# A change to a kernel

A Trainium2 kernel in raw Bass. Each change is traced through the code before it is run; then its result is given, and at the end why.

## The inputs

From the reference program:

~~~python
kernel_name = 'mk_perceiver_d1_seqx_r4_73dd31'
~~~

The reference program's inputs, by name, type and shape:

~~~text
x: float32 [1, 128, 512]
ctx_2048: float32 [1, 12544, 512]
mask_BxS2_ff1: float32 [1, 12544]
L0_xattn_Wq: float32 [512, 512]
L0_xattn_bq: float32 [512]
L0_xattn_Wk: float32 [512, 512]
L0_xattn_bk: float32 [512]
L0_xattn_Wv: float32 [512, 512]
L0_xattn_bv: float32 [512]
L0_xattn_Wqf: float32 [64, 32]
L0_xattn_Wkf: float32 [64, 32]
L0_xattn_Wo: float32 [512, 512]
L0_xattn_bo: float32 [512]
L0_attn_w_qkv: float32 [1536, 512]
L0_attn_w_swiglu: float32 [4096, 512]
L0_attn_w_out: float32 [512, 2048]
L0_ffn_w_router: float32 [2, 512]
L0_ffn_w_fc: float32 [2, 2048, 512]
L0_ffn_w_proj: float32 [2, 512, 2048]
~~~

## The kernel

This version passes the check below. Parts that the changes do not touch are left out, as marked.

~~~python
import concourse.bass as bass
from concourse import mybir
from contextlib import ExitStack
P = 128
D = 512
KC = D // P
NH = 16
HD = D // NH
FD = 64
NF = NH * FD
S_CTX = 12544
HALF = 256
# ... lines 13 to 17 left out
NT = S_CTX // P
GRP = P // HD
GF = GRP * FD
NPAIR = NF // P
PAIR = 2 * HD
JOBS = 4
# ... lines 24 to 26 left out
DEN_EPS = 1e-8
# ... lines 28 to 43 left out
SUM = 3
# ... lines 45 to 51 left out
def perceiver_kernel(nc, x_in, ctx_in, mask_in, wq_in, bq_in, wk_in, bk_in, wv_in, bv_in, bdq_in, bdk_in,
                     bo_in, wo_in, wr_in, stream_in, ident_in, tri_in, out):
    f32, f32r = mybir.dt.float32, mybir.dt.float32r
    ALU, ACT, AX = mybir.AluOpType, mybir.ActivationFunctionType, mybir.AxisListType
    ctx = ExitStack()
    with ctx:
        def sb(name, shape, dt=f32, where=ctx):
            return where.enter_context(nc.sbuf_tensor(name, shape, dt))
        def sem(name):
            return ctx.enter_context(nc.semaphore(name))
# ... lines 62 to 66 left out
        ident = sb("ident", [P, P])
        mask = sb("mask", [P, NT])
        bias_cols = sb("bias_cols", [P, 2 * KC])
        qf_T = sb("qf_T", [P, NPAIR, P])
        ksum_acc = sb("ksum_acc", [P, NF])
        hid_T2 = [ksum_acc[:, i * D:(i + 1) * D].rearrange("p (k t) -> p k t", k=KC) for i in range(2)]
        stat = sb("stat", [P, 32])
# ... lines 74 to 82 stand in the diff
        phase = ExitStack()
        wk_hi = sb("wk_hi", [P, KC, KC, P], f32r, phase)
        wk_lo = sb("wk_lo", [P, KC, KC, P], f32r, phase)
# ... lines 86 to 91 left out
        keys_2 = sb("keys_2", [P, 2, NPAIR, CHUNK], f32r, phase)
        fb = sb("fb", [P, 2, 2, P], f32, phase)
        kf = sb("kf", [P, 2, NPAIR, P], f32, phase)
        kf_2 = sb("kf_2", [P, 2, NPAIR, 2, P], f32r, phase)
        v_2 = sb("v_2", [P, 2, NPAIR, 2, PAIR], f32r, phase)
        phase.close()
        scope = ExitStack()
        kv_parts = sb("kv_parts", [P, NPAIR, 2, P], f32, scope)
# ... lines 100 to 113 stand in the diff
        eq = sb("eq", [P, D])
        w_hi = [sb("w_hi0", [P, KC, D], f32r)]
        gate = sb("gate", [P, 2, D])
        hid = sb("hid", [P, 2, D])
        w_hi.append(sb("w_hi1", [P, KC, D], f32r))
        w_o = sb("w_o", [P, KC, SUM + 1 + D])
# ... lines 120 to 127 left out
        raw_slot(8)
        w_hi += [sb("w_hi3", [P, KC, D], f32r), sb("w_hi4", [P, KC, D], f32r)]
        raw_slot(9)
# ... lines 131 to 140 stand in the diff
                return w_o[:, :, SUM + 1:]
            r = slot_of(g)
            if r < SLOTS_EARLY:
# ... lines 144 to 149 left out
        wexp = kv_parts[:, 0:2, :, :].rearrange("p j x f -> p (j x f)")
        wval = kv_parts[:, 2:4, :, :].rearrange("p j x f -> p (j x f)")
        rcum = kv_parts[:, 4:6, :, :].rearrange("p j x f -> p (j x f)")
# ... lines 153 to 158 left out
        z0 = staged(3 * KC * D, D)
        z0_T = staged(3 * KC * D + D, D).rearrange("p (k t) -> p k t", k=KC)
        q_T = staged(3 * KC * D + 2 * D, D).rearrange("p (k t) -> p k t", k=KC)
# ... lines 162 to 172 stand in the diff
        k_ps, v_ps = [k_bank[:, :], v_bank[:, :]], [kv_bank[1], kv_bank[2]]
        turn_ps = [kv_bank[3], f_ps[1]]
        o_ps = [v_bank, kv_bank[1]]
# ... lines 176 to 182 stand in the diff
        ident_loaded = sem("ident_loaded")
        wk_loaded = [sem(f"wk_loaded{i}") for i in range(3)]
        ctxa_loaded = [sem("ctxa_loaded0"), sem("ctxa_loaded1")]
# ... lines 186 to 193 left out
        tail_small_loaded = sem("tail_small_loaded")
# ... lines 195 to 199 left out
        consts_set = sem("consts_set")
# ... lines 201 to 231 left out
        fsum_ready = sem("fsum_ready")
        kf_ready = sem("kf_ready")
        kf_hi_ready = sem("kf_hi_ready")
        kf_lo_ready = sem("kf_lo_ready")
        ksum_added = sem("ksum_added")
# ... lines 237 to 249 stand in the diff
        actT_ready = sem("actT_ready")
        o_done = sem("o_done")
        squares_ready = sem("squares_ready")
# ... lines 253 to 280 left out
        wk_parts = [slice(0, 1), slice(1, 2), slice(2, 4)]
        ctx0_parts = [(ctx_raw, slice(0, 2), 0), (ctx_raw, slice(2, 4), 0), (ctx_raw_b, slice(0, 2), HALF),
                      (ctx_raw_b, slice(2, 4), HALF)]
# ... lines 284 to 291 left out
        def low_half(eng, g, h):
            eng.wait_ge(w_hi_ready, 2 * SPLIT.index(g) + h + 1)
            ks = slice(2 * h, 2 * h + 2)
            return eng.tensor_tensor(low(g)[:, ks, :], raw(g)[:, ks, :], high(g)[:, ks, :].bitcast(f32),
                                     ALU.subtract)
        block = ctx.enter_context(nc.Block())
        @block.sync
        def _(sp):
# ... lines 300 to 307 left out
            sp.dma_start(ident[:, :], ident_in).then_inc(ident_loaded, 16)
# ... lines 309 to 326 left out
            sp.dma_start(sum_src[0].rearrange("p (k n) -> p k n", k=KC), wo_in).then_inc(sums_loaded, 16)
            sp.dma_start(sum_src[1].rearrange("p (h f) -> p h f", h=2),
                         stream_in[2 * GD[-1]:2 * GD[-1] + 2, :, :].rearrange("h p f -> p h f")).then_inc(sums_loaded, 16)
# ... lines 330 to 336 stand in the diff
            def load_group(g):
                sp.dma_start(raw(g).rearrange("p (h k) n -> p h (k n)", h=2),
                             stream_in[2 * g:2 * g + 2, :, :].rearrange("h p f -> p h f")).then_inc(slot_loaded[slot_of(g)], 16)
            sp.wait_ge(v_done, NT)
            sp.dma_start(w_o[:, :, SUM + 1:], wo_in).then_inc(wo_loaded, 16)
            sp.wait_ge(f_done, JOBS * NT)
            load_group(4)
            load_group(5)
            sp.wait_ge(kv_done, NT + 1)
            sp.wait_ge(ksumT_done, 1)
# ... lines 347 to 349 left out
            for h in range(2):
                sp.dma_start(w_o[:, 2 * h:2 * h + 2, SUM + 1:],
# ... lines 352 to 357 left out
            for b in range(2):
                cols = slice(b * D // 2, (b + 1) * D // 2)
                sp.wait_ge(out_ready, b + 1)
                sp.dma_start(out[0, :, cols], hid[:, 0, cols]).then_inc(out_stored, 16)
            sp.wait_ge(out_stored, 32)
# ... lines 363 to 369 stand in the diff
                pool.wait_ge(var_ready, n)
                pool.tensor_tensor(stat[:, col:col + m], stat[:, col:col + m],
                                   half[:, 0:1].to_broadcast([P, m]), ALU.pow).then_inc(rstd_ready, 1)
            def split_ctx_low(g, s, t, raw=ctx_raw):
                pool.wait_ge(ctx_hi_ready, g - TILES + 1)
                cols = slice(t * P, (t + 1) * P)
                pool.tensor_tensor(ctx_lo[:, s, :, cols], raw[:, :, t % 2 * P:(t % 2 + 1) * P],
# ... lines 377 to 383 stand in the diff
            def period(c, s, splits=TILES):
                n = TILES * c
                for t in range(TILES):
# ... lines 387 to 393 stand in the diff
                               wv_hi[:, KC // 2:KC, :].bitcast(f32), ALU.subtract).then_inc(wv_lo_ready, 1)
            for t in range(TILES):
                split_ctx_low(TILES + t, 1, t, (ctx_raw, ctx_raw_b)[t // 2])
            for t in range(TILES):
                split_ctx_low(2 * TILES + t, 0, t)
                add_features(t, t, first=t == 0)
            with pool.Fori(1, LAST - 3, 2) as c:
                period(c, 1)
                period(c + 1, 0)
            period(LAST - 3, 1)
# ... lines 404 to 420 stand in the diff
            for i in range(2):
                pool.wait_ge(squares_ready, i + 1)
                pool.tensor_tensor(stat[:, 10 + i:11 + i], stat[:, 10 + i:11 + i], rms_eps[:, :], ALU.add)\
# ... lines 424 to 427 left out
            pool.wait_ge(act_ready, 6)
            pool.tensor_scalar(stat[:, 17:18], stat[:, 8:9], 1.0, None, ALU.add).then_inc(z1_scale_ready, 1)
            pool.wait_ge(z1_scale_ready, 1)
            pool.tensor_scalar(x1[:, :], x1[:, :], stat[:, 17:18], stat[:, 16:17], ALU.mult, ALU.subtract)\
# ... lines 432 to 434 left out
        def _(act):
            for i in range(3):
                act.dma_start(wk_raw[:, wk_parts[i], :, :], wk_in[:, wk_parts[i], :, :]).then_inc(wk_loaded[i], 16)
            act.wait_ge(consts_set, 1)
            act.activation(stat[:, 31:32], half[:, :], ACT.Copy)
# ... lines 440 to 442 left out
            def split_tile_high(s, t, raw=ctx_raw):
                act.activation(ctx_hi[:, s, :, t * P:(t + 1) * P], raw[:, :, t % 2 * P:(t % 2 + 1) * P], ACT.Copy)\
                   .then_inc(ctx_hi_ready, 1)
            def keys_high(c, s, m, src, n):
                act.wait_ge(k_done, KC * c + m + 1)
                for h in range(2):
                    rows = slice(PAIR * h, PAIR * (h + 1))
                    act.activation(keys_2[rows, s, 2 * m + h, 0:n], src[rows, 0:n], ACT.Identity,
                                   bias=bias_cols[rows, KC + m:KC + m + 1]).then_inc(k_hi_ready, 1)
            def values_high(n, t, first, bank=v_bank):
                act.wait_ge(v_done, n + 1)
                if not first:
                    act.wait_ge(kv_done, n - 1)
                act.activation(v_2[:, t % 2, :, 0, :], bank[:, :].rearrange("p (j e) -> p j e", e=PAIR),
                               ACT.Copy).then_inc(v_hi_ready, 1)
            def features_share(n, i, first):
                job = JOBS * n + i
                act.wait_ge(f_done, job + 1)
                if not (first and i < 2):
                    act.wait_ge(fsum_ready, job - 1)
                act.activation(fb[:, i % 2, :, :], f_ps[i % 2][:, :].rearrange("p (j x f) -> p j x f", j=2, x=2)
                               [:, :, 1, :], ACT.Copy).then_inc(fb_ready, 1)
            def features_high(n, t):
                act.wait_ge(kf_ready, n + 1)
                act.activation(kf_2[:, t % 2, :, 0, :], kf[:, t % 2, :, :], ACT.Copy).then_inc(kf_hi_ready, 1)
            def features_high_half(t, b):
                act.wait_ge(kf_ready, NT - 1 if t == 0 else NT + b)
                js = slice(b * NPAIR // 2, (b + 1) * NPAIR // 2)
                act.activation(kf_2[:, t, js, 0, :], kf[:, t, js, :], ACT.Copy).then_inc(kf_hi_ready, 1)
            def tile(n, t, first=False, keys=(), splits=()):
                for i in range(2):
                    features_share(n, i, first and t == 0)
                if not (first and t == 0):
                    features_high(n - 1, t - 1)
                values_high(n, t, first)
# ... lines 478 to 483 left out
            def tile_before_last(n, t):
                features_high(n - 1, 1)
                for i in range(JOBS):
                    features_share(n, i, False)
                values_high(n, t, False)
            def tile_last(n, t):
# ... lines 490 to 495 left out
                values_high(n, t, False, k_bank)
                for b in range(2):
                    features_high_half(1, b)
            def qkv_high(i):
                g, k = BEFORE[i // KC], i % KC
                act.activation(high(g)[:, k, :], raw(g)[:, k, :], ACT.Copy).then_inc(qkv_hi_ready, 1)
            def period(c, s, splits=TILES, keys=CHUNK, pieces=0):
                n = TILES * c
                for t in range(TILES):
                    tile(n + t, t, keys=((c + 1, 1 - s, t, k_bank, keys),),
# ... lines 506 to 508 left out
            def split_wk_high(i):
                act.wait_ge(wk_loaded[i], 16)
                act.activation(wk_hi[:, wk_parts[i], :, :], wk_raw[:, wk_parts[i], :, :], ACT.Copy).then_inc(wk_hi_ready, 1)
            def split_ctx0_high(i):
                raw, ks, at = ctx0_parts[i]
                act.activation(ctx_hi[:, 0, ks, at:at + HALF], raw[:, ks, :], ACT.Copy).then_inc(ctx0_hi_ready, 1)
# ... lines 515 to 524 left out
            act.activation(bd[:, 0, :], bdk, ACT.Copy).then_inc(bd_hi_ready, 1)
            act.wait_ge(bias_loaded, 32)
            for m in range(KC):
                keys_high(0, 0, m, k_first[m], CHUNK)
                if m == 0:
                    act.wait_ge(wv_loaded, 16)
                    act.activation(wv_hi[:, :, :], wv_raw, ACT.Copy).then_inc(wv_hi_ready, 1)
# ... lines 532 to 538 left out
            for t in range(TILES):
                tile(t, t, first=t < 2, keys=((1, 1, t, k_bank, CHUNK),), splits=((4 + t // 2, 0, t),))
# ... lines 541 to 556 left out
            def weight_half(g, h):
                ks = slice(2 * h, 2 * h + 2)
                act.activation(high(g)[:, ks, :], raw(g)[:, ks, :], ACT.Copy).then_inc(w_hi_ready, 1)
            tile_before_last(NT - 2, 0)
            act.wait_ge(v_done, TILES * LAST)
# ... lines 562 to 583 stand in the diff
            for b in range(2):
                act.wait_ge(actT_done, b + 1)
                act.activation(act_T[:, 2 * b:2 * b + 2, :], turn_ps[b][:, 0:2 * P].rearrange("p (k t) -> p k t", k=2),
                               ACT.Copy).then_inc(actT_ready, 1)
            weight_high(GG[1])
            def turned_high(n):
                for b in range(2):
                    act.wait_ge(actT_done, 2 * n - 1 + b)
                    act.activation(act_hi[:, 2 * b:2 * b + 2, :], turn_ps[b][:, 0:2 * P].rearrange("p (k t) -> p k t", k=2),
                                   ACT.Copy).then_inc(act_hi_ready, 1)
            turned_high(2)
            act.wait_ge(kv_done, NT + 1)
            weight_high(GU[1])
            act.wait_ge(tail_small_loaded, 16 * 4)
            act.activation(wr_2[:, :, 0:2], w_router[:, :, :], ACT.Copy).then_inc(wr_hi_ready, 1)
            act.wait_ge(group_used, GK + 1)
            act.activation(eq[:, :], k_ps[1], ACT.Square, scale=D ** -0.5, accum_out=stat[:, 10:11])\
               .then_inc(squares_ready, 1)
# ... lines 602 to 608 stand in the diff
            act.wait_ge(group_used, GQ + 1)
            act.wait_ge(squares_ready, 1)
            act.activation(eq[:, :], k_ps[0], ACT.Square, scale=D ** -0.5, accum_out=stat[:, 11:12])\
# ... lines 612 to 619 left out
            def hidden_turned(n):
                act.wait_ge(hidT_done, n + 1)
                t = hid_hi[n % 2][:, :, :] if n in DOWNS else hid_T2[n % 2]
                act.activation(t, f_ps[n % 2][:, :].rearrange("p (k t) -> p k t", k=KC), ACT.Copy)\
# ... lines 624 to 640 left out
            def expert_high(n):
# ... lines 642 to 644 left out
                act.activation(gate[:, n % 2, :], k_ps[n % 2], ACT.Copy, scale=0.5)\
# ... lines 646 to 656 left out
        def _(pe):
# ... lines 658 to 661 left out
            def keys_0(m, b, first=False):
                cols = slice(b * HALF, (b + 1) * HALF)
                for k in range(KC):
                    if first and k % 2 == 0:
# ... lines 666 to 670 left out
            def keys(c, s, m, jobs, n=CHUNK, apart=False):
                pe.wait_ge(ctx_lo_ready, TILES * (c - 1) + n // P)
                pe.wait_ge(k_lo_ready, 2 * (KC * c + m))
                for k in range(KC):
                    last = three(k_bank[:, 0:n], wk_hi[:, m, k, :], wk_lo[:, m, k, :],
# ... lines 676 to 684 left out
            def value_step(n, s, t, k, bank=v_bank):
                last = three(bank[:, :], ctx_hi[:, s, k, t * P:(t + 1) * P], ctx_lo[:, s, k, t * P:(t + 1) * P],
# ... lines 687 to 695 left out
            def values_last(n, s, t, jobs):
# ... lines 697 to 699 left out
                for k in range(KC):
                    value_step(n, s, t, k, k_bank if t else v_bank)
                    feature_job(*jobs[k])
            def values_0(jobs):
# ... lines 704 to 710 left out
                for j in range(NPAIR):
                    last = pe.matmul(kv_bank[j // 4][:, (j % 4) * P:(j % 4 + 1) * P], bdq[:, (j % 2) * P:(j % 2 + 1) * P],
# ... lines 713 to 717 left out
            def feature_job(c, s, n, t, i, first=False):
                if t == 0:
                    pe.wait_ge(k_lo_ready, 2 * (KC * c + i + 1))
                if not (first and t == 0 and i < 2):
                    pe.wait_ge(fsum_ready, JOBS * n + i - 1)
                for j in (2 * i, 2 * i + 1):
                    last = pe.matmul(f_ps[i % 2][:, (j % 2) * 2 * P:(j % 2 + 1) * 2 * P],
# ... lines 725 to 727 left out
            def key_values(n, t, first=False):
                pe.wait_ge(v_lo_ready, n + 1)
                pe.wait_ge(kf_lo_ready, n + 1)
                for j in range(NPAIR):
                    last = key_value(j, t, first and j % 2 == 0, False)
                last.then_inc(kv_done, 1)
            def key_value(j, t, start, stop):
                return pe.matmul(kv_ps[:, j, :, :].rearrange("p x f -> p (x f)"),
# ... lines 736 to 746 stand in the diff
                    jobs = [(0, 0, t, t, i, True) for i in range(JOBS)]
                    if t == 0:
                        values_0(jobs)
# ... lines 750 to 755 left out
                    if t > 0:
                        key_values(t - 1, t + 1, first=t == 1)
            def period(c, s, n_keys=CHUNK):
                n = TILES * c
                for t in range(TILES):
                    jobs = [(c, s, n + t, t, i) for i in range(JOBS)]
# ... lines 762 to 764 left out
            def period_last(c, s):
                n = TILES * c
                for t in range(LAST_TILES):
# ... lines 768 to 792 stand in the diff
                              start=True, stop=True)
            def transposes(ps, src):
                for k in range(KC):
                    last = pe.transpose(ps[:, k * P:(k + 1) * P], src[:, k * P:(k + 1) * P], ident[:, :])
# ... lines 797 to 820 left out
            full = slice(0, D)
# ... lines 822 to 825 left out
            def turn_half(n, b, src):
                pe.wait_ge(act_ready, 2 * n - 1 + b)
                for k in (2 * b, 2 * b + 1):
                    last = pe.transpose(turn_ps[b][:, k % 2 * P:(k % 2 + 1) * P], src[:, k * P:(k + 1) * P], ident[:, :])
# ... lines 830 to 845 left out
            def two_halves(outs, x, w, done, ready, between, n, src):
                with_sum, rest = slice(SUM, SUM + 1 + D // 2), slice(SUM + 1 + D // 2, SUM + 1 + D)
# ... lines 848 to 857 left out
                product(outs[0][:, 0:1 + D // 2], with_sum, 3).then_inc(done[0], 1)
                for k in range(between is not None, KC - 1):
# ... lines 860 to 866 stand in the diff
                    pe.wait_ge(wk_lo_ready, m + 1)
                keys_0(m, 0, m == 0)
            for m in range(KC):
                keys_0(m, 1, m == 0)
                if m == 0:
                    pe.wait_ge(ident_loaded, 16)
                    pe.wait_ge(z0_ready, 2)
                    transposes(f_ps[0], z0).then_inc(z0T_done, 1)
            pe.wait_ge(z0T_ready, 1)
            pe.wait_ge(wq_loaded, 32)
            for m in range(KC):
                for k in range(KC):
                    last = pe.matmul(f_ps[1][:, m * P:(m + 1) * P], wq[:, k, m * P:(m + 1) * P],
# ... lines 880 to 885 left out
                period(c + 1, 0)
            period(LAST - 3, 1)
# ... lines 888 to 928 stand in the diff
            def key_sum(b):
                pe.wait_ge(expk_ready, b + 1)
                pe.matmul(key_sum_ps[b], tri[:, :], wexp[:, halves[b]], start=True, stop=True).then_inc(cum_done, 1)
            pe.wait_ge(tail_small_loaded, 16 * 4)
# ... lines 933 to 940 left out
            def weighted_sum(b):
                pe.wait_ge(wval_ready, b + 1)
                pe.matmul(sum_ps[b], tri[:, :], wval[:, halves[b]], start=True, stop=True).then_inc(cum_done, 1)
            for b, cols in enumerate(halves):
# ... lines 945 to 950 left out
            for _ in range(2):
                pe.matmul(kv_bank[3][:, 0:D // 2], ident[:, :], x_sb[:, 0:D // 2], start=True, stop=True)
            turn_half(3, 0, att)
            weighted_sum(1)
            def hidden_turn(n):
# ... lines 956 to 960 left out
                transposes(f_ps[n % 2], hid[:, n % 2, :]).then_inc(hidT_done, 1)
            def down_outs(last_one):
                return [(half_ps[b][:, 0:D // 2], halves[b]) for b in range(2)] if last_one else [(wide_ps, full)]
            def hidden_down(n, g, first, last_one):
# ... lines 965 to 967 left out
                for ps, cols in down_outs(last_one):
                    for k in range(KC):
                        last = pe.matmul(ps, hid_T2[n % 2][:, k, :], w[:, k, cols], start=(first or last_one) and k == 0,
                                         stop=(last_one or g in WIDE_LAST) and k == KC - 1)
                    if last_one and cols is halves[0]:
                        last.then_inc(half_done, 1)
                last.then_inc(group_used, 1)
            def hidden_down_split(n, g, first, last_one):
# ... lines 976 to 978 left out
                for ps, cols in down_outs(last_one):
                    for x, w, low_w in ((hid_hi, high(g), False), (hid_hi, low(g), True), (hid_lo, high(g), False)):
                        if x is hid_lo:
                            pe.wait_ge(hidT_lo_ready, i + 1)
                        for k in range(KC):
                            if low_w and k % 2 == 0:
                                wait_low(g, k // 2)
                            last = pe.matmul(ps, x[n % 2][:, k, :], w[:, k, cols],
                                             start=(first or last_one) and x is hid_hi and not low_w and k == 0,
                                             stop=(last_one or g in WIDE_LAST) and x is hid_lo and k == KC - 1)
                    if last_one and cols is halves[0]:
# ... lines 990 to 992 left out
            for n in range(nd + 1):
                if n < nd:
# ... lines 995 to 998 left out
                    else:
                        group_turning(GG[0], k_ps[0], 3, att)
# ... lines 1001 to 1033 left out
        def _(dve):
            links = [0]
            def link(ins):
                links[0] += 1
                ins.then_inc(chain, 1)
                dve.wait_ge(chain, links[0])
            def moments_of(src):
                link(dve.bn_stats(stat[:, 0:6], src))
                link(dve.bn_aggr(stat[:, 6:8], stat[:, 0:6]))
                dve.tensor_scalar(stat[:, 8:9], stat[:, 7:8], LN_EPS, None, ALU.add).then_inc(var_ready, 1)
            def normed(n, dst, src, ready):
                dve.wait_ge(rstd_ready, n)
                for cols in halves:
                    dve.tensor_scalar(dst[:, cols], src[:, cols], stat[:, 6:7], stat[:, 8:9],
                                      ALU.subtract, ALU.mult).then_inc(ready, 1)
            def keys_low(c, s, m, src, n):
                for h in range(2):
                    dve.wait_ge(k_hi_ready, 2 * (KC * c + m) + h + 1)
                    rows, other = slice(PAIR * h, PAIR * (h + 1)), slice(PAIR * (1 - h), PAIR * (2 - h))
                    dve.scalar_tensor_tensor(
                        out=keys_2[other, s, 2 * m + h, 0:n], in0=src[rows, 0:n],
                        scalar=bias_cols[rows, KC + m:KC + m + 1],
                        in1=keys_2[rows, s, 2 * m + h, 0:n].bitcast(f32), op0=ALU.add, op1=ALU.subtract)\
                       .then_inc(k_lo_ready, 1)
            def values_low(n, t, bank=v_bank):
                dve.wait_ge(v_hi_ready, n + 1)
                dve.tensor_tensor(v_2[:, t % 2, :, 1, :], bank[:, :].rearrange("p (j e) -> p j e", e=PAIR),
                                  v_2[:, t % 2, :, 0, :].bitcast(f32), ALU.subtract).then_inc(v_lo_ready, 1)
            def features_sum(n, t, i, first):
                if i == 0 and not first:
                    dve.wait_ge(ksum_added, n - 1)
                    dve.wait_ge(kf_lo_ready, n - 1)
                dve.wait_ge(fb_ready, JOBS * n + i + 1)
                dve.tensor_tensor(kf[:, t % 2, 2 * i:2 * i + 2, :],
                                  f_ps[i % 2][:, :].rearrange("p (j x f) -> p j x f", j=2, x=2)[:, :, 0, :],
                                  fb[:, i % 2, :, :], ALU.add).then_inc(fsum_ready, 1)
            def masked_features(n, t):
                dve.wait_ge(fsum_ready, JOBS * n + JOBS)
                dve.tensor_scalar(kf[:, t % 2, :, :], kf[:, t % 2, :, :], 0.0, mask[:, bass.ds(n, 1)], ALU.max,
                                  ALU.mult)\
                   .then_inc(kf_ready, 1)
            def features_low(n, t):
                dve.wait_ge(kf_hi_ready, n + 1)
                dve.tensor_tensor(kf_2[:, t % 2, :, 1, :], kf[:, t % 2, :, :], kf_2[:, t % 2, :, 0, :].bitcast(f32),
                                  ALU.subtract)\
                   .then_inc(kf_lo_ready, 1)
            def features_low_half(t, b):
                js = slice(b * NPAIR // 2, (b + 1) * NPAIR // 2)
                dve.wait_ge(kf_hi_ready, NT - 1 + 2 * t + b)
                dve.tensor_tensor(kf_2[:, t, js, 1, :], kf[:, t, js, :], kf_2[:, t, js, 0, :].bitcast(f32),
                                  ALU.subtract).then_inc(kf_lo_ready, 1)
            def masked_features_last(b):
                js = slice(b * NPAIR // 2, (b + 1) * NPAIR // 2)
                dve.wait_ge(fsum_ready, JOBS * (NT - 1) + 2 * b + 2)
                dve.tensor_scalar(kf[:, 1, js, :], kf[:, 1, js, :], 0.0, mask[:, NT - 1:NT], ALU.max, ALU.mult)\
                   .then_inc(kf_ready, 1)
            def tile(n, t, first=False, keys=()):
                features_sum(n, t, 0, first)
                features_sum(n, t, 1, False)
                if first and t == 0:
# ... lines 1094 to 1097 left out
                for i in range(2, JOBS):
# ... lines 1099 to 1105 left out
            def tile_before_last(n, t):
# ... lines 1107 to 1109 left out
                for i in range(2, JOBS):
# ... lines 1111 to 1113 left out
            def tile_last(n, t):
# ... lines 1115 to 1123 left out
                values_low(n, t, k_bank)
# ... lines 1125 to 1130 left out
            def row_sum(i, k):
                dve.tensor_reduce(row_sums[:, i, k:k + 1], sum_src[i][:, k * D:(k + 1) * D], AX.X, ALU.add)\
                   .then_inc(row_sums_ready, 1)
            def period(c, s, keys=CHUNK, pieces=0, sums=None):
                n = TILES * c
                for t in range(TILES):
# ... lines 1137 to 1141 left out
                    tile(n + t, t, keys=((c + 1, 1 - s, t, k_bank, keys),))
            def queries_out():
                for b in range(2):
                    dve.wait_ge(qf_done, b + 1)
                    dve.tensor_scalar(qf_T[:, 4 * b:4 * b + 4, :], kv_bank[b].rearrange("p (k t) -> p k t", k=4),
# ... lines 1147 to 1172 left out
            dve.tensor_copy(z0_T, f_ps[0][:, :].rearrange("p (k t) -> p k t", k=KC)).then_inc(z0T_ready, 1)
# ... lines 1174 to 1179 left out
            for m in range(KC):
                last = dve.tensor_scalar(q_T[:, m, :], f_ps[1][:, m * P:(m + 1) * P], bias_cols[:, m:m + 1],
                                         None, ALU.add)
# ... lines 1183 to 1185 left out
            for t in range(TILES):
                tile(t, t, first=t < 2, keys=((1, 1, t, k_bank, CHUNK),))
# ... lines 1188 to 1199 left out
            tile_before_last(NT - 2, 0)
            tile_last(NT - 1, 1)
            dve.wait_ge(kv_done, NT)
            dve.tensor_reduce(kv_parts[:, 0:4, 0, :], kv_ps[:, 0:4, :, :].rearrange("p j x f -> p j f x"), AX.X, ALU.add)\
               .then_inc(kv_left[0], 1)
            dve.wait_ge(tail_small_loaded, 16 * 4)
            link(dve.scalar_tensor_tensor(out=x1[:, :], in0=x_sb[:, :], scalar=1.0, in1=bo[:, :], op0=ALU.mult,
                                          op1=ALU.add, accum_out=stat[:, 14:15]))
# ... lines 1208 to 1228 stand in the diff
                                  act_hi[:, 2 * b:2 * b + 2, :].bitcast(f32), ALU.subtract).then_inc(actT_ready, 1)
            def centered(n, ps, waits, col):
                waits[0]()
                link(dve.tensor_scalar(stat[:, col:col + 1], ps[0][:, 0:1], stat[:, 14:15], -1.0 / D, ALU.add, ALU.mult))
                for b, cols in enumerate(halves):
                    if b == 1:
                        waits[1]()
                    dve.scalar_tensor_tensor(out=x1[:, cols], in0=ps[b][:, 1 - b:1 - b + D // 2],
                                             scalar=stat[:, col:col + 1], in1=x1[:, cols], op0=ALU.add, op1=ALU.add)\
                       .then_inc(act_ready, 1)
                    if b == 0:
                        dve.wait_ge(act_ready, 2 * n - 1)
                        dve.bn_stats(moments[:, 0, :], x1[:, cols])
                turned_low(n, 0)
                dve.wait_ge(act_ready, 2 * n)
                links[0] += 1
                dve.bn_stats(moments[:, 1, :], x1[:, halves[1]]).then_inc(chain, 1)
                turned_low(n, 1)
                dve.wait_ge(chain, links[0])
                link(dve.bn_aggr(stat[:, 6:8], moments[:, :, :].rearrange("p b s -> p (b s)")))
            low_pieces(0, 1)
            centered(2, o_ps, [lambda: dve.wait_ge(o_done, 1), lambda: dve.wait_ge(o_done, 2)], 16)
            dve.tensor_scalar(stat[:, 8:9], stat[:, 7:8], LN_EPS, None, ALU.add)
            link(dve.tensor_scalar(stat[:, 9:10], stat[:, 7:8], 1.0 + RMS_EPS, RMS_EPS * LN_EPS, ALU.mult, ALU.add))
            dve.tensor_scalar(rms_eps[:, :], stat[:, 9:10], RMS_EPS, None, ALU.mult).then_inc(var_ready, 1)
# ... lines 1254 to 1259 left out
            def value_product(b, sem_, count):
                cols = halves[b]
                dve.wait_ge(sem_, count)
                dve.scalar_tensor_tensor(out=wval[:, cols], in0=val_ps[b], scalar=stat[:, 9:10], in1=wexp[:, cols],
                                         op0=ALU.mult, op1=ALU.mult).then_inc(wval_ready, 1)
            def gated(b):
                link(dve.tensor_tensor(rcum[:, halves[b]], rcum[:, halves[b]], eq[:, halves[b]], ALU.mult))
            def attended(b):
                dve.wait_ge(cum_done, 3 + b)
                dve.tensor_tensor(att[:, halves[b]], sum_ps[b], rcum[:, halves[b]], ALU.mult).then_inc(act_ready, 1)
            def inverse(b):
                dve.wait_ge(rcum_ready, b + 1)
                link(dve.reciprocal(rcum[:, halves[b]], rcum[:, halves[b]]))
# ... lines 1273 to 1285 left out
            def hidden_low(n):
                dve.wait_ge(hidT_ready, n + 1)
                dve.tensor_tensor(hid_lo[n % 2][:, :, :], f_ps[n % 2][:, :].rearrange("p (k t) -> p k t", k=KC),
# ... lines 1289 to 1291 left out
            for n in range(nd):
# ... lines 1293 to 1295 left out
                link(dve.tensor_tensor(e, k_ps[n % 2], e, ALU.mult))
# ... lines 1297 to 1299 left out
                dve.tensor_tensor(hid[:, n % 2, :], v_ps[n % 2], e, ALU.mult).then_inc(hid_ready, 1)
# ... lines 1301 to 1303 left out
            def wide_added(g, **kw):
                dve.wait_ge(group_used, g + 1)
                link(dve.scalar_tensor_tensor(out=x1[:, :], in0=wide_ps, scalar=1.0, in1=x1[:, :], op0=ALU.mult,
                                              op1=ALU.add, **kw))
# ... lines 1308 to 1310 left out
            dve.tensor_scalar(stat[:, 8:9], stat[:, 7:8], LN_EPS, None, ALU.add).then_inc(var_ready, 1)
# ... lines 1312 to 1314 left out
            dve.tensor_tensor(stat[:, 13:14], stat[:, 8:9], stat[:, 8:9], ALU.mult)
            link(dve.tensor_scalar(logit[:, 0:2], v_ps[0][:, 0:2], stat[:, 8:9], None, ALU.mult))
            link(dve.scalar_tensor_tensor(out=logit[:, 0:2], in0=v_ps[0][:, 2:4], scalar=stat[:, 8:9], in1=logit[:, 0:2],
                                          op0=ALU.mult, op1=ALU.add))
            link(dve.tensor_reduce(logit[:, 2:3], logit[:, 0:2], AX.X, ALU.max))
            dve.tensor_scalar(logit[:, 2:3], logit[:, 2:3], -1.0, None, ALU.mult).then_inc(logit_neg_ready, 1)
            dve.wait_ge(expl_ready, 1)
            link(dve.tensor_reduce(logit[:, 5:6], logit[:, 3:5], AX.X, ALU.add))
            link(dve.reciprocal(logit[:, 5:6], logit[:, 5:6]))
            link(dve.tensor_scalar(logit[:, 3:5], logit[:, 3:5], logit[:, 5:6], stat[:, 13:14], ALU.mult, ALU.mult))
            link(dve.tensor_tensor(logit[:, 6:7], logit[:, 3:4], logit[:, 4:5], ALU.is_ge))
            link(dve.tensor_scalar(logit[:, 7:8], logit[:, 6:7], -1.0, 1.0, ALU.mult, ALU.add))
            link(dve.tensor_tensor(logit[:, 6:8], logit[:, 6:8], logit[:, 3:5], ALU.mult))
            for n in range(2 * nd):
# ... lines 1329 to 1331 left out
                link(dve.tensor_tensor(h, k_ps[n % 2], h, ALU.max))
                dve.scalar_tensor_tensor(out=hid[:, n % 2, :], in0=h, scalar=logit[:, 6 + e:7 + e], in1=h,
                                         op0=ALU.mult, op1=ALU.mult).then_inc(hid_ready, 1)
# ... lines 1335 to 1339 left out
            for b, cols in enumerate(halves):
# ... lines 1341 to 1344 left out
                dve.scalar_tensor_tensor(out=hid[:, 0, cols], in0=half_ps[b][:, 0:D // 2], scalar=stat[:, 18:19],
                                         in1=x1[:, cols], op0=ALU.subtract, op1=ALU.add).then_inc(out_ready, 1)
def kernel(**inputs):
# ... lines 1348 to 1354 left out
    def blocks(w, heads):
        b = np.zeros((HD * heads, FD * heads), w.dtype)
        for h in range(heads):
            b[HD * h:HD * (h + 1), FD * h:FD * (h + 1)] = w.T
# ... lines 1359 to 1397 left out
~~~

## The check

Each version is built for the chip and then run in the instruction-level simulator with its race detector on. The run must end, and the outputs must be finite and agree with the reference within bounds. A version can fail by a data race, a semaphore race, a deadlock, NaN or inf, wrong values, a read of memory that it has not written, or a refusal by the build. The simulator fills memory that was never written with NaN and refuses most reads of bytes that still belong to an earlier tile. The race detector takes semaphore waits and drains, with what follows from them, as order. Queue order serves between TensorE's matmuls and transposes, except in the row-tile case below; on another engine it does not order a compute instruction's write after an earlier compute instruction's read, whatever the distance. It also counts as data races, when nothing orders them, two engines on one PSUM bank and 32-partition quadrant, reads included; two matmuls from different row tiles of one tiling mode into one bank and quadrant; and two Pool instructions in which different Q7 cores both read or both write the same 16 partitions, the cores being counted from each operand's start partition. A wait on an engine's compute instruction covers its earlier compute instructions. Most reads of SBUF or PSUM bytes last written under another tensor's name are refused, padding included.

## Change 1, to the kernel above

~~~diff
--- before.py
+++ after.py
@@ -74,9 +74,7 @@
         moments = sb("moments", [P, 2, 6])
         half = sb("half", [P, 1])
         rms_eps = sb("rms_eps", [P, 1])
-        ones = sb("ones", [P, PAIR])
         row_sums = sb("row_sums", [P, 2, KC])
-        den = sb("den", [P, NH])
         rden = sb("rden", [P, NH])
         logit = sb("logit", [P, 8])
         w_router = sb("w_router", [P, KC, 2])
@@ -100,14 +98,13 @@
         scope.close()
         hid_hi = [sb(f"hid_hi{i}", [P, KC, P], f32r) for i in range(2)]
         hid_lo = [sb(f"hid_lo{i}", [P, KC, P], f32r) for i in range(2)]
-        kv_k = sb("kv_k", [P, NPAIR, PAIR])
-        ksum_k = sb("ksum_k", [P, NPAIR, PAIR])
-        bv = sb("bv", [P, D])
+        read_k = sb("read_k", [P, NPAIR, 2, PAIR])
+        ones_bv = sb("ones_bv", [P, 1 + NPAIR, PAIR])
         bo = sb("bo", [P, D])
         tri = sb("tri", [P, P])
         att = sb("att", [P, D])
         wr_2 = sb("wr_2", [P, KC, 4], f32r)
-        spare = sb("spare", [P, 368 - KC * (SUM + 1)])
+        spare = sb("spare", [P, 368 - PAIR - KC * (SUM + 1)])
         act_hi = sb("act_hi", [P, KC, P], f32r)
         act_lo = sb("act_lo", [P, KC, P], f32r)
         x1 = sb("x1", [P, D])
@@ -131,10 +128,11 @@
         w_hi += [sb(f"w_hi{i}", [P, KC, D], f32r) for i in (5, 6, 7)]
         raw_slot(10)
         halves = [slice(0, D // 2), slice(D // 2, D)]
-        def by_head(a):
-            return a.rearrange("p (h e) -> p h e", e=HD)
         def per_head(a, b):
-            return a[:, b * NH // 2:(b + 1) * NH // 2].unsqueeze(2).to_broadcast([P, NH // 2, HD])
+            return a[:, b * NH // 2:(b + 1) * NH // 2].rearrange("p (j h) -> p j h", h=2).unsqueeze(3)\
+                .to_broadcast([P, NPAIR // 2, 2, HD])
+        def diagonal(b, h):
+            return slice(FD * h, FD * (h + 1)), slice(HD * h, HD * (h + 1)), slice(4 * b, 4 * b + 4)
         act_T = hid[:, 1, :].rearrange("p (k t) -> p k t", k=KC)
         def raw(g):
             if g == GD[-1]:
@@ -162,11 +160,8 @@
         bdq = staged(3 * KC * D + 3 * D, GF)
         bdk = staged(3 * KC * D + 3 * D + GF, P)
         sum_src = [early[:, i * KC * D:(i + 1) * KC * D] for i in range(2)]
-        def bank(name):
-            return ctx.enter_context(nc.psum_tensor(name, [P, 512], f32))
-        k_bank = bank("k_bank")
-        v_bank = bank("v_bank")
-        f_ps = [bank("f_ps0"), bank("f_ps1")]
+        side_ps = ctx.enter_context(nc.psum_tensor("side_ps", [P, NPAIR, 2 * P], f32))
+        v_bank, *f_ps, k_bank = [side_ps[:, 2 * b:2 * b + 2, :].rearrange("p a c -> p (a c)") for b in range(4)]
         kv_ps = ctx.enter_context(nc.psum_tensor("kv_ps", [P, NPAIR, 2, P], f32))
         kv_bank = [kv_ps[:, 2 * b:2 * b + 2, :, :].rearrange("p a b c -> p (a b c)") for b in range(4)]
         k_first = [k_bank, v_bank, kv_bank[2], kv_bank[3]]
@@ -176,7 +171,8 @@
         val_ps = [kv_bank[1][:, 0:D // 2], kv_bank[2][:, 0:D // 2]]
         sum_ps = [f_ps[1][:, 0:D // 2], kv_bank[0][:, 0:D // 2]]
         key_sum_ps = [f_ps[0][:, 0:D // 2], v_bank[:, 0:D // 2]]
-        num_ps, den_ps = kv_bank[0:2], [v_bank[:, :], kv_bank[2]]
+        read_ps = kv_bank[0:2]
+        sum_cols, turn_cols = slice(0, 2 * PAIR), slice(PAIR, PAIR + P)
         wide_ps = kv_bank[0]
         half_ps = [kv_bank[3], kv_bank[1]]
         x_loaded = sem("x_loaded")
@@ -237,13 +233,10 @@
         kv_done = sem("kv_done")
         ksumT_done = sem("ksumT_done")
         kv_left = [sem("kv_left0"), sem("kv_left1")]
-        den_left = sem("den_left")
-        bv_den_ready = sem("bv_den_ready")
         kvT_done = sem("kvT_done")
-        kv_k_ready = [sem("kv_k_ready0"), sem("kv_k_ready1")]
+        kv_k_ready = sem("kv_k_ready")
         kv_zero = sem("kv_zero")
         ksum_ready = sem("ksum_ready")
-        den_done = sem("den_done")
         num_done = sem("num_done")
         act_ready = sem("act_ready")
         actT_done = sem("actT_done")
@@ -330,7 +323,8 @@
             with sp.Fori(4 + NPIECE, NH_CTX) as h:
                 load_half(h)
             sp.wait_ge(k_done, KC * (LAST + 1))
-            sp.dma_start(bv[:, :], bv_in).then_inc(tail_small_loaded, 16)
+            sp.dma_start(ones_bv[:, 1:1 + NPAIR, :], bv_in.rearrange("p (j e) -> p j e", e=PAIR))\
+              .then_inc(tail_small_loaded, 16)
             sp.dma_start(bo[:, :], bo_in).then_inc(tail_small_loaded, 16)
             sp.dma_start(tri[:, :], tri_in).then_inc(tail_small_loaded, 16)
             sp.dma_start(w_router[:, :, :], wr_in).then_inc(tail_small_loaded, 16)
@@ -363,7 +357,6 @@
         @block.gpsimd
         def _(pool):
             pool.memset(half[:, :], -0.5).then_inc(consts_set, 1)
-            pool.memset(ones[:, :], 1.0).then_inc(consts_set, 1)
             pool.memset(ksum_acc[:, :], 0.0).then_inc(consts_set, 1)
             pool.memset(stat[:, 20:21], CUM_EPS).then_inc(consts_set, 1)
             def rstd(n, col, m):
@@ -377,7 +370,7 @@
                                    ctx_hi[:, s, :, cols].bitcast(f32), ALU.subtract).then_inc(ctx_lo_ready, 1)
             def add_features(n, t, first=False):
                 pool.wait_ge(kf_ready, n + 1)
-                pool.wait_ge(consts_set, 3) if first else pool.wait_ge(ksum_added, n)
+                pool.wait_ge(consts_set, 2) if first else pool.wait_ge(ksum_added, n)
                 pool.tensor_tensor(ksum_acc[:, :].rearrange("p (j f) -> p j f", f=P),
                                    ksum_acc[:, :].rearrange("p (j f) -> p j f", f=P), kf[:, t % 2, :, :], ALU.add)\
                     .then_inc(ksum_added, 1)
@@ -387,7 +380,7 @@
                     if t < splits:
                         split_ctx_low(n + 2 * TILES + t, s, t)
                     add_features(n + t, t)
-            pool.wait_ge(consts_set, 3)
+            pool.wait_ge(consts_set, 2)
             rstd(1, 8, 1)
             pool.wait_ge(wv_hi_ready, 1)
             pool.tensor_tensor(wv_lo[:, KC // 2:KC, :], wv_raw[:, KC // 2:KC, :],
@@ -404,17 +397,12 @@
             period(LAST - 2, 0, splits=LAST_TILES)
             period(LAST - 1, 1, splits=0)
             pool.wait_ge(k_done, KC * (LAST + 1))
-            pool.memset(kv_k[:, :, :], 0.0).then_inc(kv_zero, 1)
-            pool.memset(ksum_k[:, :, :], 0.0).then_inc(kv_zero, 1)
+            pool.memset(ones_bv[:, 0, :], 1.0).then_inc(kv_zero, 1)
+            pool.memset(read_k[:, :, :, :], 0.0).then_inc(kv_zero, 1)
             add_features(NT - 2, 0)
             pool.wait_ge(row_sums_ready, 2 * KC)
             pool.wait_ge(v_done, NT)
             pool.tensor_copy(w_o[:, :, SUM], row_sums[:, 0, :]).then_inc(sums_placed, 1)
-            pool.wait_ge(tail_small_loaded, 16 * 4)
-            for b, cols in enumerate(halves):
-                pool.wait_ge(den_left, b + 1)
-                pool.tensor_tensor(by_head(att[:, cols]), by_head(bv[:, cols]), per_head(den, b), ALU.mult)\
-                    .then_inc(bv_den_ready, 1)
             pool.wait_ge(o_done, 2)
             pool.tensor_copy(w_o[:, :, SUM], row_sums[:, 1, :]).then_inc(sums_placed, 1)
             rstd(2, 8, 2)
@@ -562,22 +550,18 @@
             weight_half(GG[0], 0)
             tile_last(NT - 1, 1)
             weight_half(GG[0], 1)
-            act.wait_ge(ksumT_done, 1)
-            act.wait_ge(kv_zero, 2)
-            for h in range(2):
-                rows, cols = slice(FD * h, FD * (h + 1)), slice(HD * h, HD * (h + 1))
-                last = act.activation(ksum_k[rows, :, cols],
-                                      v_bank[rows, :].rearrange("p (j e) -> p j e", e=PAIR)[:, :, cols], ACT.Copy)
-            last.then_inc(ksum_ready, 1)
             act.wait_ge(kv_done, NT + 1)
             for b in (2, 3):
                 act.activation(kv_parts[:, 2 * b:2 * b + 2, :, :], kv_ps[:, 2 * b:2 * b + 2, :, :], ACT.Copy)\
                    .then_inc(kv_left[1], 1)
+            act.wait_ge(kv_zero, 2)
             for b in range(2):
-                act.wait_ge(den_done, b + 1)
-                act.activation(den[:, b * NH // 2:(b + 1) * NH // 2],
-                               den_ps[b][:, 0:D // 2].rearrange("p (h e) -> p h e", e=HD)[:, :, 0], ACT.Copy)\
-                   .then_inc(den_left, 1)
+                act.wait_ge(kvT_done, b + 1)
+                for h in (1, 0):
+                    rows, cols, js = diagonal(b, h)
+                    if h == 0:
+                        act.wait_ge(kv_k_ready, 2 * b + 1)
+                    act.activation(read_k[rows, js, 1, cols], side_ps[rows, js, cols], ACT.Copy).then_inc(ksum_ready, 1)
             act.wait_ge(v_done, NT)
             act.wait_ge(f_done, JOBS * NT)
             weight_high(GU[0])
@@ -602,7 +586,7 @@
             act.wait_ge(rms_ready, 1)
             for cols in halves:
                 act.activation(wexp[:, cols], k_ps[1][:, cols], ACT.Exp, scale=stat[:, 10:11]).then_inc(expk_ready, 1)
-            act.wait_ge(consts_set, 4)
+            act.wait_ge(consts_set, 3)
             for b, cols in enumerate(halves):
                 act.wait_ge(cum_done, 1 + b)
                 act.activation(rcum[:, cols], key_sum_ps[b], ACT.Identity, bias=stat[:, 20:21]).then_inc(rcum_ready, 1)
@@ -736,11 +720,12 @@
                                  v_2[:, t % 2, j, :, :].rearrange("p x e -> p (x e)"),
                                  kf_2[:, t % 2, j, :, :].rearrange("p x f -> p (x f)"),
                                  start=start, stop=stop, skip_group_check=True)
-            def feature_sums(part, b):
-                for j in range(b * NPAIR // 2, (b + 1) * NPAIR // 2):
-                    last = pe.matmul(v_bank[:, j * PAIR:(j + 1) * PAIR],
-                                     kf[:, 1, j, :] if part else ksum_acc[:, j * P:(j + 1) * P], ones[:, :],
-                                     start=part == 0 and j == 0, stop=part == 1, skip_group_check=True)
+            def feature_sums(part, js):
+                for j in js:
+                    last = pe.matmul(side_ps[:, j, sum_cols].rearrange("p (x e) -> p x e", e=PAIR),
+                                     kf[:, 1, j, :] if part else ksum_acc[:, j * P:(j + 1) * P],
+                                     ones_bv[:, 0:j + 2:j + 1, :], start=part == 0 and j % 2 == 0, stop=False,
+                                     skip_group_check=True)
                 return last
             def period_0():
                 for t in range(TILES):
@@ -768,25 +753,31 @@
                     values_last(n + t, s, t, [(c, s, n + t, t, i) for i in range(JOBS)])
                     if t == 0:
                         key_values(n - 1, 1)
+                def key_values_half(t, b, stop):
+                    pe.wait_ge(kf_lo_ready, NT - 1 + 2 * t + b)
+                    for j in range(b * NPAIR // 2, (b + 1) * NPAIR // 2):
+                        last = key_value(j, t, False, stop)
+                    return last
                 pe.wait_ge(ksum_added, NT - 1)
-                for b in range(2):
-                    feature_sums(0, b)
+                pe.wait_ge(kv_zero, 1)
+                pe.wait_ge(tail_small_loaded, 16 * 4)
                 pe.wait_ge(v_lo_ready, NT - 1)
-                for b in range(2):
-                    pe.wait_ge(kf_lo_ready, NT - 1 + b)
-                    for j in range(b * NPAIR // 2, (b + 1) * NPAIR // 2):
-                        last = key_value(j, 0, False, False)
-                last.then_inc(kv_done, 1)
-                for b in range(2):
-                    pe.wait_ge(kf_ready, NT + b)
-                    last = feature_sums(1, b)
-                last.then_inc(ksumT_done, 1)
+                feature_sums(0, (0, 1))
+                key_values_half(0, 0, False)
+                pe.wait_ge(fsum_ready, JOBS * NT - 1)
+                feature_sums(0, (2, 3))
+                key_values_half(0, 1, False).then_inc(kv_done, 1)
+                pe.wait_ge(fsum_ready, JOBS * NT)
+                feature_sums(0, (4, 5))
+                pe.wait_ge(kf_ready, NT)
+                feature_sums(1, range(4))
+                pe.wait_ge(kf_ready, NT + 1)
+                feature_sums(1, (4, 5))
                 pe.wait_ge(v_lo_ready, NT)
                 for b in range(2):
-                    pe.wait_ge(kf_lo_ready, NT + 1 + b)
-                    for j in range(b * NPAIR // 2, (b + 1) * NPAIR // 2):
-                        last = key_value(j, 1, False, True)
-                    last.then_inc(kv_done, 1)
+                    key_values_half(1, b, True).then_inc(kv_done, 1)
+                feature_sums(0, (6, 7))
+                feature_sums(1, (6, 7)).then_inc(ksumT_done, 1)
             def keep_warm(n, by=None, of=None):
                 for _ in range(n):
                     pe.matmul(k_bank[:, :], ident[:, :] if by is None else by, x_sb[:, :] if of is None else of,
@@ -860,7 +851,7 @@
                     product(outs[1][:, 0:D // 2], rest, k)
                 turn_half(n, 0, src)
                 product(outs[1][:, 0:D // 2], rest, KC - 1).then_inc(done[1], 1)
-            pe.wait_ge(consts_set, 3)
+            pe.wait_ge(consts_set, 2)
             keep_warm(3, ksum_acc[:, 0:P], ksum_acc[:, 0:D])
             for m in range(KC):
                 if m < 3:
@@ -888,41 +879,32 @@
             period(LAST - 2, 0)
             period(LAST - 1, 1, HALF)
             period_last(LAST, 0)
-            def denominators(js):
-                for j in js:
-                    last = pe.matmul(den_ps[j // 4][:, j % 4 * PAIR:(j % 4 + 1) * PAIR], qf_T[:, j, :], ksum_k[:, j, :],
-                                     start=True, stop=True)
-                return last
-            def turned_pairs(b, js, xs):
+            def turned_pairs(js, xs):
                 for j in js:
                     for x in range(xs):
-                        last = pe.matmul(f_ps[b][:, (j % 4) * P:(j % 4 + 1) * P], kv_parts[:, j, x, :], ident[:, :],
-                                         is_transpose=True, start=x == 0, stop=x == xs - 1, skip_group_check=True)
+                        last = pe.matmul(side_ps[:, j, turn_cols], kv_parts[:, j, x, :], ident[:, :],
+                                         is_transpose=True, start=False, stop=x == xs - 1, skip_group_check=True)
                 return last
-            def numerators(b):
-                pe.wait_ge(kv_k_ready[b], 1)
+            def read_out(b):
+                pe.wait_ge(kv_k_ready, 2 * b + 2)
+                pe.wait_ge(ksum_ready, 2 * b + 2)
                 for j in range(4 * b, 4 * b + 4):
-                    last = pe.matmul(num_ps[b][:, j % 4 * PAIR:(j % 4 + 1) * PAIR], qf_T[:, j, :], kv_k[:, j, :],
-                                     start=True, stop=True)
+                    last = pe.matmul(read_ps[b][:, j % 4 * P:(j % 4 + 1) * P], qf_T[:, j, :],
+                                     read_k[:, j, :, :].rearrange("p x e -> p (x e)"), start=True, stop=True)
                 last.then_inc(num_done, 1)
-            pe.wait_ge(ksum_ready, 1)
-            denominators(range(3))
             pe.wait_ge(kv_left[0], 1)
-            turned_pairs(0, range(4), 1).then_inc(kvT_done, 1)
+            turned_pairs(range(4), 1).then_inc(kvT_done, 1)
             for part in range(2):
                 pe.wait_ge(kv_left[1], part + 1)
-                last = turned_pairs(1, (4 + 2 * part, 5 + 2 * part), 2)
+                last = turned_pairs((4 + 2 * part, 5 + 2 * part), 2)
             last.then_inc(kvT_done, 1)
-            denominators(range(3, 4)).then_inc(den_done, 1)
-            denominators(range(4, NPAIR)).then_inc(den_done, 1)
-            numerators(0)
-            numerators(1)
+            read_out(0)
+            read_out(1)
             def attention_ready(b):
                 pe.wait_ge(actT_ready, b + 1)
             turn_half(1, 0, att)
             pe.wait_ge(wo_loaded, 16)
             pe.wait_ge(sums_placed, 1)
-            pe.wait_ge(den_left, 2)
             two_halves(o_ps, act_T, w_o, [o_done, o_done], attention_ready,
                        lambda: turn_half(1, 1, att), 2, x1)
             group_turning(GK, k_ps[1], 2, x1)
@@ -1208,21 +1190,21 @@
             dve.wait_ge(kv_zero, 2)
             for b in range(2):
                 dve.wait_ge(kvT_done, b + 1)
-                parts = f_ps[b][:, :].rearrange("p (j x e) -> p j e x", j=4, x=2)
+                parts = side_ps[:, 4 * b:4 * b + 4, turn_cols].rearrange("p j (x e) -> p j e x", x=2)
                 for h in range(2):
-                    rows, cols = slice(FD * h, FD * (h + 1)), slice(HD * h, HD * (h + 1))
-                    last = dve.tensor_reduce(kv_k[rows, 4 * b:4 * b + 4, cols], parts[rows, :, cols, :], AX.X, ALU.add)
-                last.then_inc(kv_k_ready[b], 1)
+                    rows, cols, js = diagonal(b, h)
+                    if h == 1:
+                        dve.wait_ge(ksum_ready, 2 * b + 1)
+                    dve.tensor_reduce(read_k[rows, js, 0, cols], parts[rows, :, cols, :], AX.X, ALU.add)                       .then_inc(kv_k_ready, 1)
             for b, cols in enumerate(halves):
                 hs = slice(b * NH // 2, (b + 1) * NH // 2)
-                dve.wait_ge(den_left, b + 1)
-                link(dve.tensor_scalar(rden[:, hs], den[:, hs], DEN_EPS, None, ALU.add))
+                read = read_ps[b].rearrange("p (j x h e) -> p x j h e", x=2, h=2, e=HD)
+                dve.wait_ge(num_done, b + 1)
+                link(dve.tensor_scalar(rden[:, hs].rearrange("p (j h) -> p j h", h=2), read[:, 1, :, :, 0], DEN_EPS, None,
+                                       ALU.add))
                 link(dve.reciprocal(rden[:, hs], rden[:, hs]))
-                dve.wait_ge(bv_den_ready, b + 1)
-                dve.wait_ge(num_done, b + 1)
-                link(dve.tensor_tensor(att[:, cols], num_ps[b][:, 0:D // 2], att[:, cols], ALU.add))
-                dve.tensor_tensor(by_head(att[:, cols]), by_head(att[:, cols]), per_head(rden, b), ALU.mult)\
-                   .then_inc(act_ready, 1)
+                dve.tensor_tensor(att[:, cols].rearrange("p (j h e) -> p j h e", h=2, e=HD), read[:, 0, :, :, :],
+                                  per_head(rden, b), ALU.mult).then_inc(act_ready, 1)
             def turned_low(n, b):
                 dve.wait_ge(act_hi_ready, 2 * (n - 2) + b + 1)
                 dve.tensor_tensor(act_lo[:, 2 * b:2 * b + 2, :], turn_ps[b][:, 0:2 * P].rearrange("p (k t) -> p k t", k=2),
~~~

### Trace

**Step 1. The hunks.**
- a. `ones` and `den` go.
- b. `kv_k`, `ksum_k`, `bv` become `read_k` [P,8,2,64] and `ones_bv` [P,9,64]; `spare` loses 64.
- c. `per_head` becomes 4-D; `diagonal` is new.
- d. Four banks become `side_ps` [P,8,256]: `v_bank` pairs 0,1; `f_ps[0]` 2,3; `f_ps[1]` 4,5; `k_bank` 6,7.
- e. `read_ps = kv_bank[0:2]`; `sum_cols` 0:128; `turn_cols` 64:192.
- f. Three semaphores go; `kv_k_ready` becomes single.
- g. `bv_in` loads into `ones_bv[:, 1:9]`.
- h. Pool: `consts_set` counts drop; new memsets on `kv_zero`; the `att` product goes.
- i. ScalarE copies `side_ps` into `read_k[..,1,..]`.
- j. `consts_set` 4 becomes 3.
- k. `feature_sums` writes `side_ps[:, j, sum_cols]`; `period_last` is reordered.
- l. `turned_pairs` accumulates with `start=False`; `read_out` replaces two products.
- m. VectorE reduces into `read_k[..,0,..]` and reads `read_ps`.

**Step 2. Space and names.** Elements per partition before: 512+512+512+`spare`, plus `ones` 64 and `den` 16. After: 1024+576+`spare`−64. From `hid_hi` on the total is unchanged at 1536, and earlier offsets move down 320 bytes. PSUM is 8 KiB + 8 KiB. `ones_bv` row 0 comes from the memset, rows 1 to 8 from the DMA, and `read_k` from its memset. Both writers follow `k_done, KC * (LAST + 1)`, the wait the old tensors had. The PE reads `ones_bv` after `kv_zero, 1` and `tail_small_loaded, 16 * 4`. Every byte is written under its own name first.

**Step 3. `consts_set`.** Increments are now `half` 1, `ksum_acc` 2, `stat[:, 20:21]` 3. The waits 2, 2, 2 and 3 name the same memsets as the old 3, 3, 3 and 4. On `kv_zero`, 1 is the ones row and 2 is `read_k`.

**Step 4. The bank of each `start`.** NT = 98, JOBS·NT = 392. Tile 96 has its values in `v_bank`, and tile 97 in `k_bank` (`k_bank if t else v_bank`). Jobs 388 to 391 use `f_ps[i % 2]`.
- Pairs (0,1), `v_bank`: after `v_lo_ready, 97`. That is `values_low` of tile 96, which waited on `v_hi_ready`. The bank is free.
- Pairs (2,3), `f_ps[0]`: after `fsum_ready, 391`. That is job 390, the last in this bank, which waited on `fb_ready` 391.
- Pairs (4,5), `f_ps[1]`: after `fsum_ready, 392`, job 391.
- Pairs (6,7), `k_bank`: after `v_lo_ready, 98`, tile 97's `values_low(n, t, k_bank)`.

Each overwrite has a wait on its last reader.

**Step 5. Written-bits.** The Trainium skill, "PSUM — Partial Sum Buffer", states that `first_mm` clears the bits of the whole bank, and that later matmuls add where a bit is set and overwrite where it is clear. For j=0, `start` clears the bank and writes columns 0:128. For j=1 it writes 256:384 onto clear bits and overwrites. Part 1 adds to both. Each bank gets exactly one `start` (j=0,2,4,6), before its part 1. The moving operand `ones_bv[:, 0:j + 2:j + 1, :]` picks rows 0 and j+1: rows 0,1 for j=0 and rows 0,8 for j=7. Columns 0:64 therefore hold the feature sum, and 64:128 hold that sum times `bv`, given that `bv` is equal on all partitions as its old elementwise use requires.

**Step 6. Does the transpose add?** `turn_cols` covers 64:192. Columns 64:128 have set bits and add; columns 128:192 are clear and overwrite. For pairs 4 to 7, x=1 then adds on all 128 columns. The page's exception, a transpose that never accumulates, concerns 1- and 2-byte elements, and it records that an fp32 transpose sets its bits. `kv_parts` is f32, so the general rule of step 5 applies. The reduce over `x` in `"p j (x e) -> p j e x"` sums the 64:128 and 128:192 halves: kv high plus low plus ksum·bv. Then q·(kv + ksum·bv) = num + den·bv, the old `att` sum. Off-diagonal blocks are never copied and stay zero in `read_k`.

**Step 7. Part 1 inputs.** `kf[:, 1, j]` for j 0 to 3 follows `kf_ready, 98` (first masked half), and j 4 to 7 follows `kf_ready, 99`. `ksum_acc` follows `ksum_added, 97`. `key_values_half(t, b)` waits on 97+2t+b: 97, 98, 99, 100, equal to the old NT−1+b and NT+1+b. `kv_done` still reaches NT−1, NT, NT+1 at the same matmuls.

**Step 8. A cycle in `period_last`?** `fsum_ready` 391 and 392 need `fb_ready` and `f_done` from jobs already issued. The old PE already waited on `kf_ready, NT + b`, which implies those counts, but after `kv_done` 97; now 391 and 392 bracket it. The wait on 391 precedes `kv_done` 97, so ScalarE's share of job 390 must not sit behind a wait on it. `values_high(97)` waits on `kv_done` only for `n - 1` = 96. The rest of both `tile_last` bodies is left out. The printed waits show no cycle.

**Step 9. ScalarE and VectorE on `side_ps`.** For b=0 both engines read pairs 0 to 3. Rows 0:64 are quadrants 0,1, and rows 64:128 are quadrants 2,3.
- VectorE h=0 runs (rows 0:64), giving `kv_k_ready` 1. ScalarE h=1 runs (rows 64:128), giving `ksum_ready` 1.
- VectorE h=1 waits on `ksum_ready, 1`. ScalarE h=0 waits on `kv_k_ready, 1`.
- For b=1 the counts are 3 and 3, in the other two banks.

Same-quadrant pairs are ordered, and neither engine's first instruction waits on the other. The PE meanwhile transposes into pairs 4 to 7, other banks, and b=1 waits on `kvT_done, 2`. The writes to `read_k` differ in index 0 or 1 and follow `kv_zero, 2`.

**Step 10. `read_out` into `kv_bank[0:2]`.** Its waits 2b+2 cover all four copies. The earlier reader is VectorE's reduce of `kv_ps[:, 0:4]`, covered by `kv_left[0], 1`. Columns per j run (x, h, e), matching `"p (j x h e) -> p x j h e"`. VectorE reads bank 0 after `num_done, 1` while `read_out(1)` writes bank 1. Each instruction has at most one PSUM input, and the operands have at most three free dims. `att` is now first written by this product, both halves.

**Step 11. Removed waits.**
- `den_left, 2` guarded `v_bank` before `two_halves`. Its last readers are now the b=0 copies, covered by `read_out(0)`.
- `o_ps[1] = kv_bank[1]` is read by VectorE up to `act_ready` 2, while the PE's first printed wait is `act_ready` 1. The old code read `num_ps[1]` at the same point, though finished one link earlier. `turn_half(1, 1, att)` waits on `act_ready, 2` as `between`, and the printed `outs[1]` loop starts at `between is not None`. Where k=0 and `between()` stand is left out.
- `turn_half(1, 0)` writes `kv_bank[3]`, covered by `kv_left[1], 2`. `turn_half(1, 1)` writes `f_ps[1]`, covered by `read_out(1)`.
- `k_bank` is covered the same way before `k_ps[0]` is written.
- ScalarE's `ksumT_done` wait is replaced by `kvT_done`, a later PE matmul.

**Step 12. `ksumT_done` for SP.** It now fires after `kv_done` NT+1, on the last read of `kf` and `ksum_acc`. SP waits on both before its further loads, so the memory under them is released no earlier than needed.

**Step 13. Forecast.** No fault follows from the printed lines. The riskiest new access is the pair of engines reading one `side_ps` bank, closed by `dve.wait_ge(ksum_ready, 2 * b + 1)` and `act.wait_ge(kv_k_ready, 2 * b + 1)`. Next are the `start=False` transposes onto mixed bits, settled by the single `start` at `j % 2 == 0`. The open points are the unseen lines of `two_halves` and `tile_last`. The version should pass.

Verdict before the run: it passes the check (chance of passing: 66 in 100).

### Result

The version passed the check. It also gave the right result on a Trainium2 chip.

## Why change 1 passed

A near version failed with a data race:

~~~text
PsumBankConflict: PSUM bank conflict (core 0): Activation READ(side_ps) and the earlier PE WRITE(side_ps) both use PSUM bank 0, partitions 0-31, and nothing orders them: the earlier instruction is PE instruction #4041 and engine Activation is only synchronized with PE instructions through #4039.
Prior Instruction I-3100 :  PE Matmult out=[dt.float32@side_ps_set+320:[[2048, 128], [1, 128]]] in=[dt.float32@ident_set:[[128, 128], [1, 128]], dt.float32@kv_parts_set+256:[[2048, 128], [1, 128]]] start_tensor_calc=False stop_tensor_calc=True is_transpose=True tile_size=(128, 128) tile_position=(0, 0) 
[cut]
~~~

From that version to this one (the hunks that bear on the fault; 2 others are left out):

~~~diff
--- before.py
+++ after.py
@@ -132,4 +132,6 @@
             return a[:, b * NH // 2:(b + 1) * NH // 2].rearrange("p (j h) -> p j h", h=2).unsqueeze(3)\
                 .to_broadcast([P, NPAIR // 2, 2, HD])
+        def diagonal(b, h):
+            return slice(FD * h, FD * (h + 1)), slice(HD * h, HD * (h + 1)), slice(4 * b, 4 * b + 4)
         act_T = hid[:, 1, :].rearrange("p (k t) -> p k t", k=KC)
         def raw(g):
@@ -553,10 +555,12 @@
                 act.activation(kv_parts[:, 2 * b:2 * b + 2, :, :], kv_ps[:, 2 * b:2 * b + 2, :, :], ACT.Copy)\
                    .then_inc(kv_left[1], 1)
-            act.wait_ge(ksumT_done, 1)
             act.wait_ge(kv_zero, 2)
-            for h in range(2):
-                rows, cols = slice(FD * h, FD * (h + 1)), slice(HD * h, HD * (h + 1))
-                last = act.activation(read_k[rows, :, 1, cols], side_ps[rows, :, cols], ACT.Copy)
-            last.then_inc(ksum_ready, 1)
+            for b in range(2):
+                act.wait_ge(kvT_done, b + 1)
+                for h in (1, 0):
+                    rows, cols, js = diagonal(b, h)
+                    if h == 0:
+                        act.wait_ge(kv_k_ready, 2 * b + 1)
+                    act.activation(read_k[rows, js, 1, cols], side_ps[rows, js, cols], ACT.Copy).then_inc(ksum_ready, 1)
             act.wait_ge(v_done, NT)
             act.wait_ge(f_done, JOBS * NT)
@@ -883,5 +887,6 @@
                 return last
             def read_out(b):
-                pe.wait_ge(kv_k_ready[b], 1)
+                pe.wait_ge(kv_k_ready, 2 * b + 2)
+                pe.wait_ge(ksum_ready, 2 * b + 2)
                 for j in range(4 * b, 4 * b + 4):
                     last = pe.matmul(read_ps[b][:, j % 4 * P:(j % 4 + 1) * P], qf_T[:, j, :],
@@ -1189,7 +1193,8 @@
                 parts = side_ps[:, 4 * b:4 * b + 4, turn_cols].rearrange("p j (x e) -> p j e x", x=2)
                 for h in range(2):
-                    rows, cols = slice(FD * h, FD * (h + 1)), slice(HD * h, HD * (h + 1))
-                    last = dve.tensor_reduce(read_k[rows, 4 * b:4 * b + 4, 0, cols], parts[rows, :, cols, :], AX.X, ALU.add)
-                last.then_inc(kv_k_ready[b], 1)
+                    rows, cols, js = diagonal(b, h)
+                    if h == 1:
+                        dve.wait_ge(ksum_ready, 2 * b + 1)
+                    dve.tensor_reduce(read_k[rows, js, 0, cols], parts[rows, :, cols, :], AX.X, ALU.add)                       .then_inc(kv_k_ready, 1)
             for b, cols in enumerate(halves):
                 hs = slice(b * NH // 2, (b + 1) * NH // 2)
~~~

The change puts the feature sums and the transposed `kv_parts` into the same `side_ps` banks, which ScalarE and VectorE both read. The rule comes from the Trainium skill, "PSUM — Partial Sum Buffer": two engines on one bank and 32-partition quadrant collide even at disjoint columns, so the guard goes by bank and quadrant. The message applies the same rule.

The near version's ScalarE copy waited on `ksumT_done, 1`, raised before `turned_pairs`. The message shows a transpose writing `side_ps_set+320`, 128 columns. That is 256 + 64: pair 1, `turn_cols`, columns 320:448 of bank 0. ScalarE's read of `side_ps[rows, :, cols]` on partitions 0-31 takes columns 0:32 and 256:288 of that bank. The columns differ, but bank and quadrant agree, and ScalarE was ordered only through #4039 against PE #4041. The original kernel was safe with that wait because its transposes wrote `f_ps`, not `v_bank`.

This version closes it with `act.wait_ge(kvT_done, b + 1)`, and copies only `js`, so b=0 stays out of the banks of pairs 4 to 7. Both readers now start from one count, so they take opposite row halves and cross on `kv_k_ready, 2 * b + 1` and `ksum_ready, 2 * b + 1`. No run shown has the `kvT_done` wait without those two waits, so their need rests on the rule.

The trace in hindsight. Steps 9 and 11 decided it: step 11 noted `kvT_done` replacing `ksumT_done`, the line whose absence failed the near version, though step 13 ranked the two-reader crossing above it.

Step 8's count holds: `key_values(n - 1, 1)` of tile 95 brings `kv_done` to 96, `key_values_half(0, 1, False)` to 97 between the waits on `fsum_ready` 391 and 392, and the b=0 stop to 98, the count of `dve.wait_ge(kv_done, NT)`. 

Steps 8 and 11 rested on left-out lines (`tile_last`, `two_halves`); the pass settles both. The chip result confirms step 6's accumulating fp32 transposes for these inputs.

To carry over. When a change moves the outputs of two TensorE stages into one PSUM bank, check that each ScalarE or VectorE reader of that bank and quadrant is ordered against every TensorE write there, either waiting on it or being waited for by TensorE before it, even where the columns are disjoint, and that the two readers are ordered against each other.
